# A change to a kernel

A Trainium2 kernel in raw Bass. Each change is traced through the code before it is run; then its result is given, and at the end why.

## The inputs

The reference program's inputs, by name, type and shape:

~~~text
x: float32 [8, 512, 512]
ctx_1024: float32 [8, 120, 512]
g_xattn: float32 [1]
g_ffn: float32 [1]
L0_xattn_Wq: float32 [512, 512]
L0_xattn_bq: float32 [512]
L0_xattn_Wk: float32 [512, 512]
L0_xattn_bk: float32 [512]
L0_xattn_Wv: float32 [512, 512]
L0_xattn_bv: float32 [512]
L0_xattn_We: float32 [8, 512, 512]
L0_xattn_be: float32 [8, 512]
L0_xattn_Wo: float32 [512, 512]
L0_xattn_bo: float32 [512]
L0_ffn_w_gate: float32 [512, 8]
L0_ffn_w_expert: float32 [512, 512]
L0_ffn_b_expert: float32 [512]
~~~

## The kernel

This version passes the check below. Parts that the changes do not touch are left out, as marked.

~~~python
from contextlib import ExitStack
import concourse.bass as bass
from concourse import mybir
F32 = mybir.dt.float32
F32R = mybir.dt.float32r
F16 = mybir.dt.float16
BF16 = mybir.dt.bfloat16
U32 = mybir.dt.uint32
ALU = mybir.AluOpType
ACT = mybir.ActivationFunctionType
AX = mybir.AxisListType
P = 128
B, S, D = 8, 512, 512
SK = 120
H, DK = 16, 32
NE = 8
CAP = 100
NT = S // P
NK = D // P
HJ = P // DK
# ... lines 21 to 26 left out
FFN_SCALE = 64.0
# ... lines 28 to 33 left out
NX = 4
STACK = 3 * DK + 1
NW = 4
ACT_STACKS = ((2, 0), (2, 1))
STACK_DMAS = 3 * HJ - len(ACT_STACKS)
FAR = 1.0e6
def build(nc, x, ctx, g_xattn, g_ffn, Wq, bq, Wk, bk, Wv, bv, We, be, Wo, bo, w_gate, w_expert, b_expert, out):
    assert x.shape == (B, S, D) and ctx.shape == (B, SK, D) and H * DK == D
    x_rows = x.rearrange("b (t p) d -> b p t d", p=P)
    out_rows = out.rearrange("b (t p) d -> b p t d", p=P)
    out_flat = out.rearrange("b s d -> (b s) d")
    k_scratch = nc.dram_tensor("k_scratch", (B, 3 * DK, HJ, NK * SK), F16, kind="Internal").ap()
    with ExitStack() as st:
        def sb(name, shape, dt):
            return st.enter_context(nc.sbuf_tensor(name, shape, dt))
        def sem(name):
            return st.enter_context(nc.semaphore(name))
        xb = sb("xb", [P, NX, NT, D], F32)
        wqT_hi = sb("wqT_hi", [P, NK, D], F16)
        wqT_lo = sb("wqT_lo", [P, NK, D], F16)
# ... lines 54 to 60 left out
        ident = sb("ident", [P, P], F32)
# ... lines 62 to 90 left out
        place_iota = sb("place_iota", [P, CAP], F32)
# ... lines 92 to 120 left out
        xn_hi = sb("xn_hi", [P, NK, NT, P], F16)
        xn_lo = sb("xn_lo", [P, NK, NT, P], F16)
# ... lines 123 to 128 left out
        xn = sb("xn", [P, NT, D], F32)
        xnT_hi = sb("xnT_hi", [P, NK, S], F16)
        xnT_lo = sb("xnT_lo", [P, NK, S], F16)
        k_stack = sb("k_stack", [P, 2, HJ, NK * SK], F16)
        q_hi = sb("q_hi", [P, NK, S], F16)
        q_lo = sb("q_lo", [P, NK, S], F16)
        q_stack = sb("q_stack", [P, HJ, NK, S], F16)
# ... lines 136 to 144 left out
        choice = sb("choice", [P, NT, NE], BF16)
        l_sum = sb("l_sum", [P, NT], F32)
        gate = sb("gate", [P, NT], F32)
        place_all = sb("place_all", [P, NT, NE], F32)
        place = sb("place", [P, NT], F32)
        place_hot = sb("place_hot", [P, NT, CAP], F32)
# ... lines 151 to 156 stand in the diff
        coef = sb("coef", [CAP, NE], F32)
        row_shift = sb("row_shift", [CAP, NE], F32)
        bias_coef = sb("bias_coef", [CAP, NE], F32)
        last_gate = sb("last_gate", [P, NT], F32)
        ps = st.enter_context(nc.psum_tensor("ps", [P, 8, 512], F32))
        quad = ps[:, 0:4, :]
# ... lines 163 to 170 left out
        s_wt = {n: [sem(f"s_{n}{i}") for i in range(NK)] for n in ("wkT", "wvT", "wqT", "woT")}
# ... lines 172 to 178 left out
        s_x = [sem(f"s_xload{i}") for i in range(NX)]
# ... lines 180 to 187 left out
        s_xth = sem("s_xth")
        s_xtl = sem("s_xtl")
# ... lines 190 to 195 left out
        s_ms = sem("s_ms")
# ... lines 197 to 199 left out
        s_rq = sem("s_rq")
        s_rsk = sem("s_rsk")
        s_rsh = sem("s_rsh")
        s_sc = sem("s_sc")
# ... lines 204 to 215 left out
        s_x1 = sem("s_x1")
        s_st = sem("s_st")
        s_bn2 = sem("s_bn2")
        s_mv2 = sem("s_mv2")
# ... lines 220 to 226 stand in the diff
        s_mgh = sem("s_mgh")
        s_mgl = sem("s_mgl")
# ... lines 229 to 242 left out
        s_en = sem("s_en")
        s_tb = sem("s_tb")
# ... lines 245 to 251 left out
        s_wehi = sem("s_wehi")
        s_welo = sem("s_welo")
        s_ga = [sem(f"s_ga{e}") for e in range(NE)]
        s_txn = sem("s_txn")
        s_tt = sem("s_tt")
        s_thi = sem("s_thi")
        s_tlo = sem("s_tlo")
        s_tmm = sem("s_tmm")
        s_to = sem("s_to")
        s_sca = sem("s_sca")
        s_x2h = sem("s_x2h")
        s_x2l = sem("s_x2l")
        s_lm = sem("s_lm")
# ... lines 265 to 469 left out
        def run(over, order):
            for r in over:
# ... lines 472 to 479 stand in the diff
            n = tail_uses.index((kind, i))
            if n < 2:
                e.wait_ge(s_tab, B - 1 - n)
                return
            kind, i = tail_uses[n - 2]
# ... lines 485 to 495 stand in the diff
            return g0_b if b == B - 3 else g1_b
        def turn_rows(e, dst, src, s):
            e.dma_start(dst.rearrange("p k (t s) -> p (k t) s", t=NT), src.rearrange("p k t s -> p (k t s)"),
# ... lines 499 to 501 left out
        def _(e):
            def load(dst, src, s):
                e.dma_start(dst, src).then_inc(s, 16)
            def w_view(w):
                return w.rearrange("(t p) d -> p t d", p=P)
            def load_tiles(n, w):
                for i in range(NK):
                    load(slots[slot_of[n]][:, i, :], w[i * P:(i + 1) * P, :], s_wt[n][i])
            load(bias_rows[0:NK, :], bq.rearrange("(t p) -> t p", p=P), s_bqk)
            load(bias_rows[NK:2 * NK, :], bk.rearrange("(t p) -> t p", p=P), s_bqk)
            load(bias_rows[2 * NK:3 * NK, :], bo.rearrange("(t p) -> t p", p=P), s_bqk)
# ... lines 513 to 527 left out
            for ex in range(NE):
# ... lines 529 to 537 left out
                load(slots[slot], w_view(We[ex]), s_raw[slot])
                if ex == 2:
                    load(xb[:, 1, :, :], x_rows[1], s_x[1])
            e.wait_ge(s_pt, last_turn["woT"])
            load(xb[:, 2, :, :], x_rows[2], s_x[2])
            def turn_x(b):
                e.wait_ge(s_q, 4 * b)
                e.wait_ge(s_px, b)
                e.wait_ge(s_xhi, 4 * b)
# ... lines 547 to 559 stand in the diff
                    if ok(r - 1):
                        e.wait_ge(s_st, 16 * r)
# ... lines 562 to 564 left out
                    if ok(r + 3):
                        load(xb[:, (r + 3) % NX, :, :], x_rows[r + 3], s_x[(r + 3) % NX])
                    else:
                        load(xb[:, (r + 3) % NX, :, :], w_expert.rearrange("(k p) n -> p k n", p=P), s_we)
                if ok(r + 1):
                    e.wait_ge(s_sc, 4 * (r + 1))
                    e.wait_ge(s_qhi, 4 * (r + 2))
                    for part, src in ((0, q_hi), (2, q_hi), (1, q_lo)):
                        if part == 1:
                            e.wait_ge(s_qlo, 4 * (r + 2))
# ... lines 575 to 589 stand in the diff
            def mm(out_, a, b, start=True, stop=True, **kw):
                return e.matmul(out_, a, b, start=start, stop=stop, **kw)
            def prepare(_, i):
                u = units[i]
                for s_, n in u["needs"] + u["free"]:
                    e.wait_ge(s_, n)
# ... lines 596 to 599 left out
            def parts3(bank, a_hi, a_lo, b_hi, b_lo, hi_wait=None, lo_wait=None, steps_of=slice(None)):
# ... lines 601 to 607 left out
            def scores(b, g):
                if g == 0:
                    e.wait_ge(s_setv, SETV - 2)
                    e.wait_ge(s_set, SET + 2)
                    e.wait_ge(s_rq, 16 * STACK_DMAS * (b + 1))
# ... lines 613 to 621 left out
                ins.then_inc(s_sc, 1)
            def weight_sums(b, g):
# ... lines 624 to 629 left out
                for j in range(HJ):
                    row = slice(j * DK, (j + 1) * DK)
# ... lines 632 to 634 left out
            def value_sums(b, g):
                if g:
                    e.wait_ge(s_num, 4 * b + g)
                for j in range(HJ):
                    row = slice(j * DK, (j + 1) * DK)
                    col = g * P + j * DK
                    ins = mm(num_b[row, :], v_all[:, b, col:col + DK], probs[:, g % 2, j, :])
                ins.then_inc(s_val, 1)
            def values(b, g):
                weight_sums(b, g)
                value_sums(b, g)
            def gate_mix(b, _):
                if b == 0:
                    e.wait_ge(s_pxe, 2)
                    for s_, n in made["gateT"]:
                        e.wait_ge(s_, n)
                    for k in range(NK):
# ... lines 652 to 664 stand in the diff
                        ins = mm(bank[k * DK:(k + 1) * DK, :], w[:, part, k, :], a[:, k, :], start=(i == 0), stop=(i == 2))
                return ins
            def route_x(b, _):
                e.wait_ge(s_xth, 16 * b)
                e.wait_ge(s_xtl, 16 * b)
                if ok(b - 2):
                    e.wait_ge(s_x1, 4 * (b - 1))
                if b == 0:
                    e.wait_ge(s_route, 2)
                elif b == 1:
                    e.wait_ge(s_qhi, 4)
                    e.wait_ge(s_qlo, 4)
                route3(g0_b, 0, xnT_hi, xnT_lo).then_inc(s_px, 1)
# ... lines 678 to 691 left out
            def q_begin(b, g):
                if g == 0:
                    if b == 0:
                        first_units_over(e)
                    e.wait_ge(s_xth, 16 * b)
                    e.wait_ge(s_xtl, 16 * b)
                    if ok(b - 2):
                        e.wait_ge(s_x1, 4 * (b - 1) - 1)
# ... lines 700 to 712 left out
            def q_end(b, g):
                q_steps(b, g, slice(6, 3 * NK)).then_inc(s_q, 1)
# ... lines 715 to 717 left out
            def max_scores(b, g):
# ... lines 719 to 723 left out
                for t in range(NT):
                    for j in range(HJ):
                        row = slice(j * DK, (j + 1) * DK)
                        ins = mm(quad[:, j, t * SK:(t + 1) * SK], q_hi[row, g, t * P:(t + 1) * P], k_hi[row, b, g, :])
                ins.then_inc(s_ms, 1)
# ... lines 729 to 737 left out
            def mix_steps(b, t, steps_of):
                tok = slice(t * P, (t + 1) * P)
# ... lines 740 to 742 left out
            def mix_begin(b, t):
# ... lines 744 to 749 left out
                else:
                    e.wait_ge(s_x1, 4 * b + t - 1)
# ... lines 752 to 757 left out
            def mix_low(b, t):
                mix_steps(b, t, slice(2 * NK, 3 * NK)).then_inc(s_mix, 1)
# ... lines 760 to 766 left out
            def places(b, _):
                e.wait_ge(s_ch, b + 1)
                e.wait_ge(s_plr, b)
                if b == B - 2:
                    e.wait_ge(s_x1, 4 * (B - 1))
# ... lines 772 to 780 left out
            def table_rows(b, _):
                e.wait_ge(s_en, b + 1)
                e.wait_ge(s_tab, b)
                if b < B - 3:
                    e.wait_ge(s_x1, 4 * (b + 1) + 3)
                elif b == B - 3:
                    e.wait_ge(s_x1, 4 * (B - 1))
# ... lines 788 to 792 left out
                ins.then_inc(s_tb, 1)
# ... lines 794 to 800 left out
            run(range(0, B - 1), [
# ... lines 802 to 809 left out
                (mix_middle, 0, 2), (mix_low, 0, 2), (mix_high, 0, 3), (scores, 1, 0), (mix_low, 0, 3),
            ])
            def row_turn(_, x_):
                e.wait_ge(s_txn, x_ + 1)
                tail_bank_free(e, "row", x_)
                for k in range(NK):
                    ins = e.transpose(tail_bank("row", x_)[:, k * P:k * P + CAP], row_n[:, x_ % 4, k * P:(k + 1) * P],
                                      ident[0:CAP, 0:CAP])
                ins.then_inc(s_tt, 1)
            def expert3(bank, hi, lo):
                steps = [(hi(k), b(k)) for k in range(NK) for b in (lambda k: wqT_hi[:, k, :], lambda k: wqT_lo[:, k, :])]
                steps += [(lo(k), wqT_hi[:, k, :]) for k in range(NK)]
                for i, (a, b) in enumerate(steps):
                    ins = mm(bank, a, b, start=(i == 0), stop=(i == len(steps) - 1))
                return ins
# ... lines 825 to 855 stand in the diff
        def _(e):
            def act(out_, in_, func=ACT.Copy, **kw):
                return e.activation(out_, in_, func, **kw)
            def store_k(half):
                for s_, n in last_k[half]:
                    e.wait_ge(s_, n)
                for part, src in enumerate((k_hi, k_hi, k_lo)):
                    for j in range(HJ):
                        bs = slice(half * HALF, (half + 1) * HALF)
                        e.dma_start(k_scratch[bs, part * DK:(part + 1) * DK, j, :].rearrange("b d s -> d b s"),
                                    src[j * DK:(j + 1) * DK, bs, :, :].rearrange("d b g s -> d b (g s)")
# ... lines 867 to 872 left out
            def x_hi(b, t):
                e.wait_ge(s_xn, 4 * b + t + 1)
                e.wait_ge(s_xth, 16 * (b - 1))
                act(xn_hi[:, :, t, :], xn[:, t, :].rearrange("p (k s) -> p k s", k=NK)).then_inc(s_xhi, 1)
# ... lines 877 to 899 left out
            def rden_high(b, _):
# ... lines 901 to 907 left out
            def attn_high(b, g):
# ... lines 909 to 912 left out
            def exp(b, g):
                if b == 0 and g == 0:
                    e.wait_ge(s_ws, NE - 1)
                e.wait_ge(s_sc, 4 * b + g + 1)
# ... lines 917 to 919 left out
            def q_high(b, g):
                e.wait_ge(s_q, 4 * b + g + 1)
                e.wait_ge(s_rq, 16 * STACK_DMAS * b)
                e.wait_ge(s_ms, 4 * b)
                act(q_hi[:, g, :], pair_b[g % 2], ACT.Identity, bias=bias_cols[:, g:g + 1]).then_inc(s_qhi, 1)
            def stack_q(b, i):
                part, j = ACT_STACKS[i]
                e.wait_ge(s_qhi, 4 * b + 4)
                e.wait_ge(s_sc, 4 * b)
                act(q_stack[part * DK:(part + 1) * DK, j, :, :],
                    q_hi[j * DK:(j + 1) * DK, :, :]).then_inc(s_rsk, 1)
# ... lines 931 to 939 left out
            def gate_exp(b, _):
                e.wait_ge(s_lsub, b + 1)
                act(l_exp[:, :, :], l_sub[:, :, :], ACT.Exp).then_inc(s_lexp, 1)
            def expert_high(b, _):
                if b == B - 1:
                    e.wait_ge(s_we, 16)
                    e.wait_ge(s_q, 4 * B)
                    act(wqT_hi[:, :, :], xb[:, B % NX, :, :], scale=FFN_SCALE).then_inc(s_wehi, 1)
# ... lines 948 to 952 left out
            def row_norm(_, x_):
                e.wait_ge(s_ga[x_], 16)
                e.wait_ge(s_row, 2)
                if x_ >= 4:
                    e.wait_ge(s_tt, x_ - 3)
# ... lines 958 to 977 stand in the diff
                (stack_q, 1, 0),
                (stack_q, 1, 1), late_unit(1), (x_hi, 2, 0), (x_hi, 2, 1), (shift_row, 1, 0), late_unit(2),
                (x_hi, 2, 2), (x_hi, 2, 3), late_unit(3), (exp, 1, 0), late_unit(4), late_unit(5),
            ])
            run(range(0, B - 1), [
                (exp, 0, 1), (value_out, 0, 0), (exp, 0, 2), (x_hi, 2, 0), (value_out, 0, 1), (x_hi, 2, 1),
                (route_x_out, 1, 0), (exp, 0, 3), (gate_mix_high, 0, 0), (q_high, 1, 0), (x_hi, 2, 2), (x_hi, 2, 3),
                (value_out, 0, 2), (value_out, 0, 3), (gate_exp, -1, 0),
                (q_high, 1, 1), (rden_high, 0, 0), (q_high, 1, 2), (attn_high, 0, 0), (attn_high, 0, 1),
                (attn_high, 0, 2), (attn_high, 0, 3), (q_high, 1, 3),
                (stack_q, 1, 0), (stack_q, 1, 1), (expert_high, 1, 0), (shift_row, 1, 0), (exp, 1, 0),
            ])
# ... lines 990 to 1001 stand in the diff
            e.memset(wgc[:, :, :], 0.0).then_inc(s_setv, 1)
            e.memset(den_sel[:, :, :], 0.0).then_inc(s_setv, 1)
# ... lines 1004 to 1007 left out
            for g in range(NK):
                e.tensor_tensor(head_sel[:, g, :].rearrange("p (j d) -> p j d", d=DK),
                                ident[:, g::DK].unsqueeze(2).to_broadcast([P, HJ, DK]),
                                ident[:, NK + g::DK].unsqueeze(2).to_broadcast([P, HJ, DK]),
                                ALU.add).then_inc(s_setv, 1)
            e.tensor_reduce(low_row[:, :], ident[:, :].rearrange("p (m o g) -> p o m g", o=2, g=NK)[:, 1, :, :],
# ... lines 1014 to 1016 left out
            e.tensor_reduce(gate_sum[:, :], ident[:, :].rearrange("p (k c) -> p c k", k=NK)[:, 0:2 * NE, :],
# ... lines 1018 to 1022 left out
            for part in (route_hi, route_lo):
                e.memset(part[:, :, :, :], 0.0).then_inc(s_setv, 1)
# ... lines 1025 to 1029 left out
            def stats1(b, t):
                e.wait_ge(s_x[b % NX], 16 * (b // NX + 1))
                if b:
                    e.wait_ge(s_mv1, 4 * b)
                e.bn_stats(bn_raw[:, 0, t, :], xb[:, b % NX, t, :]).then_inc(s_bn1, 1)
# ... lines 1035 to 1045 left out
            def normalise1(b, t):
# ... lines 1047 to 1050 left out
                e.tensor_scalar(xn[:, t, :], xb[:, b % NX, t, :], mv[:, b % 2, t, 0:1], rstd[:, b % 2, t:t + 1],
                                ALU.subtract, ALU.mult).then_inc(s_xn, 1)
            def x_lo(b, t):
                e.wait_ge(s_xhi, 4 * (b - 1) + t + 1)
                e.wait_ge(s_xtl, 16 * (b - 1))
                e.tensor_tensor(xn_lo[:, :, t, :], xn[:, t, :].rearrange("p (k s) -> p k s", k=NK),
                                xn_hi[:, :, t, :], ALU.subtract).then_inc(s_xlo, 1)
            for i in range(N_FIRST):
                prepare(0, i)
                if units[i]["done"] == made["wg_mean"]:
# ... lines 1061 to 1064 left out
                    e.scalar_tensor_tensor(out=route_lo[:, 0, :, 0:NE], in0=wgc[:, :, NE:2 * NE], scalar=GATE_SCALE,
                                           in1=route_hi[:, 0, :, 0:NE], op0=ALU.mult,
                                           op1=ALU.subtract).then_inc(s_route, 1)
# ... lines 1068 to 1076 left out
            def sum_low(_, __):
                e.wait_ge(s_sumh, 1)
                e.scalar_tensor_tensor(out=sum_lo[:, :, :], in0=w_sum[:, :, :], scalar=SUM_SCALE, in1=sum_hi[:, :, :],
                                       op0=ALU.mult, op1=ALU.subtract).then_inc(s_suml, 1)
# ... lines 1081 to 1092 left out
            def rden_low(b, _):
                e.wait_ge(s_rhi, b + 1)
                e.wait_ge(s_rec, b + 1)
                e.scalar_tensor_tensor(out=rden_both[:, :], in0=rden[:, :], scalar=low_row[:, 0:1],
                                       in1=rden_hi[:, :], op0=ALU.mult, op1=ALU.subtract).then_inc(s_rlo, 1)
            def divide(b, g):
                e.wait_ge(s_bc, 4 * b + g + 1)
                e.tensor_tensor(attn[:, g, :], (den_b, num_b)[g % 2], attn[:, g, :], ALU.mult).then_inc(s_at, 1)
            def x1_tile(b, t):
                e.wait_ge(s_mix, 4 * b + t + 1)
                e.wait_ge(s_xbias, b + 1)
                row = xb[:, b % NX, t, :]
                e.scalar_tensor_tensor(out=row, in0=pair_b[t % 2], scalar=1.0 / (ATTN_SCALE * MIX_SCALE), in1=row,
                                       op0=ALU.mult, op1=ALU.add).then_inc(s_x1, 1)
            def stats2(b, t):
                e.wait_ge(s_x1, 4 * b + t + 1)
                e.wait_ge(s_mv2, 4 * b)
                e.bn_stats(bn_raw[:, 1, t, :], xb[:, b % NX, t, :]).then_inc(s_bn2, 1)
            def moments2(b, _):
                if ok(b - 2):
                    e.wait_ge(s_en, b - 1)
# ... lines 1114 to 1116 left out
            def moment2(b, t):
                e.wait_ge(s_bn2, 4 * b + t + 1)
                e.bn_aggr(mv[:, 2 + b % 2, t, :], bn_raw[:, 1, t, :]).then_inc(s_mv2, 1)
            def normalise2(b, t):
# ... lines 1121 to 1123 left out
                e.tensor_scalar(xn[:, t, :], xb[:, b % NX, t, :], mv[:, 2 + b % 2, t, 0:1],
                                rstd[:, 2 + b % 2, t:t + 1], ALU.subtract, ALU.mult).then_inc(s_x2n, 1)
            def q_low(b, g):
                e.wait_ge(s_qhi, 4 * b + g + 1)
                e.scalar_tensor_tensor(out=q_lo[:, g, :], in0=pair_b[g % 2], scalar=bias_cols[:, g:g + 1],
                                       in1=q_hi[:, g, :], op0=ALU.add, op1=ALU.subtract).then_inc(s_qlo, 1)
            def maxima(b, g):
                e.wait_ge(s_ms, 4 * b + g + 1)
# ... lines 1132 to 1139 left out
            def wide(a):
                return a.unsqueeze(2).to_broadcast([P, NT, NE])
            def route_sum(b, _):
# ... lines 1143 to 1148 left out
            def logit_sum(b, _):
# ... lines 1150 to 1154 left out
            def logit_gap(b, _):
# ... lines 1156 to 1159 left out
                e.tensor_tensor(l_sub[:, :, :], l_dif[:, :, :], wide(rstd[:, 2 + b % 2, :]), ALU.mult).then_inc(s_lsub, 1)
            def choose(b, _):
                e.wait_ge(s_lsub, b + 1)
                flat = "p t e -> p (t e)"
                link(e.scalar_tensor_tensor(out=ranked[:, :, :].rearrange(flat), in0=l_sub[:, :, :].rearrange(flat),
                                            scalar=0.0, in1=rank8[:, :, :].rearrange(flat),
                                            op0=ALU.is_equal, op1=ALU.mult))
                link(e.tensor_reduce(top_rank[:, :], ranked[:, :, :], AX.X, ALU.max))
                link(e.tensor_tensor(choice[:, :, :], ranked[:, :, :], wide(top_rank[:, :]), ALU.is_equal))
                for t in range(NT):
                    nxt = base_cnt[:, b % 2, t + 1, :] if t + 1 < NT else base_cnt[:, (b + 1) % 2, 0, :]
                    ins = e.tensor_tensor(nxt, base_cnt[:, b % 2, t, :], choice[:, t, :], ALU.add)
# ... lines 1172 to 1175 left out
            def gate_value(b, _):
                e.wait_ge(s_lexp, b + 1)
                e.wait_ge(s_en, b)
                link(e.tensor_reduce(l_sum[:, :], l_exp[:, :, :], AX.X, ALU.add))
                e.reciprocal(gate[:, :], l_sum[:, :]).then_inc(s_gt, 1)
            def gate_mix_low(b, _):
                if b == 0:
                    e.wait_ge(s_mgh, 1)
# ... lines 1184 to 1194 stand in the diff
                pl = places_bank(b)[:, 0:NT * NE].rearrange("p (t e) -> p t e", e=NE)
# ... lines 1196 to 1211 stand in the diff
                flat = "p w e -> p (w e)"
                tab = table[:, :, :].rearrange(flat)
                e.tensor_tensor(tab, table_bank(b)[0:CAP, 0:NW * NE], tab, ALU.add).then_inc(s_tab, 1)
# ... lines 1215 to 1223 left out
            run(range(0, B - 1), [
                (logit_sum, -1, 0), (stats1, 2, 0), (stats1, 2, 1), (stats1, 2, 2), (stats1, 2, 3), (moments1, 2, 0),
                (add_table, -2, 0), (stats2, -1, 2), (stats2, -1, 3), (moments2, -1, 0),
                (normalise1, 2, 0), (normalise1, 2, 1), (normalise1, 2, 2), (normalise1, 2, 3),
                (logit_gap, -1, 0), (choose, -1, 0), (x_lo, 2, 0), (x_lo, 2, 1), (gate_mix_low, 0, 0), (q_low, 1, 0),
                (x_lo, 2, 2), (x_lo, 2, 3), (read_places, -1, 0),
                (reciprocal, 0, 0), (maxima, 1, 0), (rden_low, 0, 0), (q_low, 1, 1),
                (divide, 0, 0), (divide, 0, 1), (q_low, 1, 2), (divide, 0, 2), (divide, 0, 3), (maxima, 1, 1),
# ... lines 1232 to 1238 stand in the diff
                link(e.tensor_scalar(far[:, :], table[:, 0, :], 0.0, FAR, ALU.is_equal, ALU.mult))
                e.scalar_tensor_tensor(out=row_ix[:, :], in0=far[:, :], scalar=-1.0, in1=table[:, 0, :],
# ... lines 1241 to 1243 left out
                e.tensor_scalar(coef[:, :], table[:, 1, :], tanh_g[0:CAP, 1:2], 1.0 / FFN_SCALE,
                                ALU.mult, ALU.mult).then_inc(s_row, 1)
                e.tensor_scalar(bias_coef[:, :], table[:, 1, :], tanh_g[0:CAP, 1:2], None, ALU.mult).then_inc(s_row, 1)
# ... lines 1247 to 1254 stand in the diff
            def row_bias(_, x_):
                e.wait_ge(s_bex, 16)
                e.wait_ge(s_txn, x_ + 1)
                e.wait_ge(s_row, 4)
                e.scalar_tensor_tensor(out=rows[:, x_, :], in0=b_bc[0:CAP, :], scalar=bias_coef[:, x_:x_ + 1],
                                       in1=rows[:, x_, :], op0=ALU.mult, op1=ALU.add).then_inc(s_rb, 1)
            def row_out(_, x_):
                e.wait_ge(s_tmm, x_ + 1)
                e.wait_ge(s_rb, x_ + 1)
                e.scalar_tensor_tensor(out=rows[:, x_, :], in0=quad[0:CAP, x_ % 4, :], scalar=coef[:, x_:x_ + 1],
                                       in1=rows[:, x_, :], op0=ALU.mult, op1=ALU.add).then_inc(s_to, 1)
            def last_attn_low(b, g):
                e.wait_ge(s_ahi, 4 * b + g + 1)
                e.wait_ge(s_mix, 4 * b)
                e.wait_ge(s_pat, b)
                e.tensor_tensor(attn_lo[:, g, :], attn[:, g, :], attn_hi[:, g, :],
# ... lines 1271 to 1279 stand in the diff
                                       op0=ALU.is_lt, op1=ALU.mult).then_inc(s_lc, 1)
                e.wait_ge(s_lc, 1)
                e.tensor_scalar(last_gate[:, :], last_coef[:, :], tanh_g[:, 1:2], None, ALU.mult).then_inc(s_lc, 1)
                e.wait_ge(s_lc, 2)
                e.tensor_scalar(last_coef[:, :], last_gate[:, :], 1.0 / FFN_SCALE, None, ALU.mult).then_inc(s_lc, 1)
            def last_bias(b, t):
                e.wait_ge(s_bex, 16)
                e.wait_ge(s_x2n, t + 1)
                e.wait_ge(s_lc, 2)
                row = xb[:, b % NX, t, :]
                e.scalar_tensor_tensor(out=row, in0=b_bc[:, :], scalar=last_gate[:, t:t + 1], in1=row,
                                       op0=ALU.mult, op1=ALU.add).then_inc(s_lb, 1)
            def last_out(b, t):
                e.wait_ge(s_lm, t + 1)
                e.wait_ge(s_lb, t + 1)
                e.wait_ge(s_lc, 3)
                row = xb[:, b % NX, t, :]
# ... lines 1297 to 1320 stand in the diff
            n = [0]
            def made_const(ins):
                n[0] += 1
                ins.then_inc(s_set, 1)
            made_const(e.memset(ident[:, :], 0.0))
            e.wait_ge(s_set, 1)
            made_const(e.affine_select(out=ident[:, :], in_=ident[:, :], compare_op=ALU.not_equal, fill=1.0,
# ... lines 1328 to 1335 left out
            made_const(e.iota(place_iota[:, :], pattern=[[1, CAP]], base=1, channel_multiplier=0,
# ... lines 1337 to 1345 left out
            def rsqrt(done_mv, s_ve, s_rs, mean_var, tmp, dst, half_c):
                e.tensor_scalar(tmp, mean_var, EPS, None, ALU.add).then_inc(s_ve, 1)
                e.wait_ge(s_ve, done_mv)
                e.tensor_tensor(dst, tmp, half_c, ALU.pow).then_inc(s_rs, 1)
# ... lines 1350 to 1357 left out
            def rstd2(b, _):
                e.wait_ge(s_mv2, 4 * b + 4)
                e.wait_ge(s_en, max(0, b - 1))
                e.wait_ge(s_lsub, max(0, b - 1))
                rsqrt(b + 1, s_ve2, s_rs2, mv[:, 2 + b % 2, :, 1], veps[:, 2, :], rstd[:, 2 + b % 2, :], neg_half[:, :])
            def last_rstd2(b, half):
                t = slice(2 * half, 2 * half + 2)
                if half == 0:
                    e.wait_ge(s_en, b - 1)
                    e.wait_ge(s_lsub, b - 1)
                e.wait_ge(s_mv2, 4 * b + 2 * half + 2)
# ... lines 1369 to 1392 left out
            def attn_low(b, g):
# ... lines 1394 to 1396 left out
                e.tensor_tensor(attn_lo[:, g, :], attn[:, g, :], attn_hi[:, g, :],
                                ALU.subtract).then_inc(s_alo, 1)
            def add_bias(b, _):
                e.wait_ge(s_setv, SETV)
                e.wait_ge(s_xn, 4 * b + 4)
                for t in range(NT):
                    row = xb[:, b % NX, t, :]
                    ins = e.tensor_tensor(row, row, mix_bias[:, :], ALU.add)
# ... lines 1405 to 1412 left out
            clear_rows(0, 0)
            run(range(2, B - 2), batch)
# ... lines 1415 to 1421 stand in the diff
                    out=rows[:, x_, :], out_offset=None, in_=out_flat[0:(B - 1) * S, :],
                    in_offset=bass.IndirectOffsetOnAxis(ap=row_ix[:, x_:x_ + 1], axis=0),
# ... lines 1424 to 1454 left out
~~~

## The check

Each version is built for the chip and then run in the instruction-level simulator with its race detector on. The run must end, and the outputs must be finite and agree with the reference within bounds. A version can fail by a data race, a semaphore race, a deadlock, NaN or inf, wrong values, a read of memory that it has not written, or a refusal by the build. The simulator fills memory that was never written with NaN and refuses most reads of bytes that still belong to an earlier tile.

## Change 1, to the kernel above

~~~diff
--- before.py
+++ after.py
@@ -151,6 +151,13 @@
         token = sb("token", [P, NT], F32)
         entry = sb("entry", [P, NT, NW, NE], F32)
         row_n = xb[0:CAP, (B - 3) % NX, :, :]
+        def blocks(a):
+            return a.rearrange("p k s -> p (k s)").rearrange("p (n s) -> p n s", s=P)
+        row_parts = [a[:, :, :, :].rearrange("p k t s -> p (k t s)").rearrange("p (x c) -> p x c", c=D)
+                     for a in (xn_hi, xn_lo)]
+        row_turned = [blocks(q_stack[:, i, :, :]) for i in (0, 1)]
+        x2_parts = [q_stack[:, i, :, :] for i in (2, 3)]
+        x2_turned = [blocks(a[:, :, :]) for a in (q_hi, q_lo)]
         last_coef = sb("last_coef", [P, NT], F32)
         far = sb("far", [CAP, NE], F32)
         row_ix = sb("row_ix", [CAP, NE], U32)
@@ -220,7 +227,8 @@
         s_ve2 = sem("s_ve2")
         s_rs2 = sem("s_rs2")
         s_x2n = sem("s_x2n")
-        s_x2t = sem("s_x2t")
+        s_x2t = [sem("s_x2th"), sem("s_x2tl")]
+        s_rowt = [sem("s_rowth"), sem("s_rowtl")]
         s_route = sem("s_route")
         s_sd1 = sem("s_sd1")
         s_mg = sem("s_mg")
@@ -472,8 +480,7 @@
                 for step, ahead, arg in order:
                     if ok(r + ahead):
                         step(r + ahead, arg)
-        tail_uses = ([("row", i) for i in range(4)] + [("mix", i) for i in range(4)]
-                     + [("row", 4), ("x2", 0), ("row", 5), ("x2", 1), ("x2", 2), ("row", 6), ("x2", 3), ("row", 7)])
+        tail_uses = [("row", i) for i in range(4)] + [("mix", i) for i in range(4)]
         def tail_bank(kind, i):
             return pair_b[tail_uses.index((kind, i)) % 2]
         def tail_bank_free(e, kind, i):
@@ -485,11 +492,8 @@
             if kind == "row":
                 e.wait_ge(s_thi, i + 1)
                 e.wait_ge(s_tlo, i + 1)
-            elif kind == "mix":
+            else:
                 e.wait_ge(s_x1, 4 * (B - 1) + i + 1)
-            else:
-                e.wait_ge(s_x2h, i + 1)
-                e.wait_ge(s_x2l, i + 1)
         def places_bank(b):
             return den_b if b == B - 1 else g1_b if b == B - 2 else g0_b
         def table_bank(b):
@@ -547,13 +551,26 @@
                 turn_rows(e, xnT_hi, xn_hi, s_xth)
                 e.wait_ge(s_xlo, 4 * b)
                 turn_rows(e, xnT_lo, xn_lo, s_xtl)
+            def store_tiles(b, tiles):
+                for t in tiles:
+                    e.wait_ge(s_x1, 4 * b + t + 1)
+                    load(out_rows[b][:, t, :], xb[:, b % NX, t, :], s_st)
+            def turn_pairs(dst, src, ready, s_):
+                for pair in range(2):
+                    for part in range(2):
+                        e.wait_ge(ready[part][0], ready[part][1] + 2 * pair + 2)
+                        e.dma_start(dst[part][:, 8 * pair:8 * (pair + 1), :],
+                                    src[part].rearrange("p x c -> p (x c)")[:, 8 * P * pair:8 * P * (pair + 1)],
+                                    transpose=True).then_inc(s_[part], 16)
             first_units_over(e)
             for r in range(-1, B):
                 if ok(r + 1):
                     slot = (r + 1) % 2
                     e.wait_ge(s_sc, 4 * max(0, r))
                     load(k_stack[0:3 * DK, slot, :, :], k_scratch[r + 1], s_ks[slot])
-                if 1 <= r < B:
+                if r == B - 1:
+                    store_tiles(B - 2, (2, 3))
+                elif r >= 1:
                     e.wait_ge(s_x1, 4 * r)
                     load(out_rows[r - 1], xb[:, (r - 1) % NX, :, :], s_st)
                 if 0 <= r <= B - 3:
@@ -575,15 +592,20 @@
                         for j in range(HJ):
                             if (part, j) not in ACT_STACKS:
                                 load(q_stack[part * DK:(part + 1) * DK, j, :, :], src[j * DK:(j + 1) * DK, :, :], s_rq)
+                    if r == B - 2:
+                        store_tiles(r, (0, 1))
                     e.wait_ge(s_sh, r + 2)
                     load(q_stack[3 * DK:STACK, :, :, :].rearrange("o j g s -> o (j g) s"),
                          shift[:, :], s_rsh)
                 if ok(r + 2):
                     turn_x(r + 2)
+            e.wait_ge(s_sc, 4 * B)
+            turn_pairs(row_turned, row_parts, ((s_thi, 4), (s_tlo, 4)), s_rowt)
+            turn_pairs(x2_turned, x2_parts, ((s_x2h, 0), (s_x2l, 0)), s_x2t)
             for t in range(NT):
                 e.wait_ge(s_lo, t + 1)
                 load(out_rows[B - 1][:, t, :], xb[:, (B - 1) % NX, t, :], s_ls)
-            e.wait_ge(s_st, 16 * (B - 1))
+            e.wait_ge(s_st, 16 * (B - 2 + NT))
             e.wait_ge(s_ls, 16 * NT)
         @block.tensor
         def _(e):
@@ -652,13 +674,6 @@
                         ins = e.transpose(g0_b[:, k * NE:(k + 1) * NE], partT[0:NE, k * P:(k + 1) * P],
                                           ident[0:NE, 0:NE])
                     ins.then_inc(s_mg, 1)
-            def x2_turn(b, t):
-                e.wait_ge(s_x2n, t + 1)
-                tail_bank_free(e, "x2", t)
-                for k in range(NK):
-                    ins = e.transpose(tail_bank("x2", t)[:, k * P:(k + 1) * P], xn[:, t, k * P:(k + 1) * P],
-                                      ident[:, :])
-                ins.then_inc(s_x2t, 1)
             def route3(bank, part, hi, lo):
                 for i, (w, a) in enumerate(((route_hi, hi), (route_lo, hi), (route_hi, lo))):
                     for k in range(NK):
@@ -825,31 +840,36 @@
             def row_product(_, x_):
                 if x_ == 0:
                     e.wait_ge(s_wehi, 1)
-                    e.wait_ge(s_welo, 1)
+                    e.wait_ge(s_welo, 2)
                     e.wait_ge(s_ex, 4 * B)
-                e.wait_ge(s_thi, x_ + 1)
-                e.wait_ge(s_tlo, x_ + 1)
-                if x_ >= 4:
+                if x_ < 4:
+                    e.wait_ge(s_thi, x_ + 1)
+                    e.wait_ge(s_tlo, x_ + 1)
+                    tok = slice(x_ * P, (x_ + 1) * P)
+                    hi, lo = (lambda k: xnT_hi[:, k, tok]), (lambda k: xnT_lo[:, k, tok])
+                else:
+                    for s_ in s_rowt:
+                        e.wait_ge(s_, 16 * ((x_ - 4) // 2 + 1))
                     e.wait_ge(s_to, x_ - 3)
-                tok = slice((x_ % 4) * P, (x_ % 4 + 1) * P)
-                expert3(quad[:, x_ % 4, :], lambda k: xnT_hi[:, k, tok], lambda k: xnT_lo[:, k, tok]).then_inc(s_tmm, 1)
+                    hi, lo = ((lambda k, a=a: a[:, (x_ - 4) * NK + k, :]) for a in row_turned)
+                expert3(quad[:, x_ % 4, :], hi, lo).then_inc(s_tmm, 1)
             def last_product(_, t):
-                e.wait_ge(s_x2h, t + 1)
-                e.wait_ge(s_x2l, t + 1)
+                for s_ in s_x2t:
+                    e.wait_ge(s_, 16 * (t // 2 + 1))
                 e.wait_ge(s_to, t + 5)
-                tok = slice(t * P, (t + 1) * P)
-                expert3(quad[:, t, :], lambda k: q_hi[:, k, tok], lambda k: q_lo[:, k, tok]).then_inc(s_lm, 1)
+                hi, lo = ((lambda k, a=a: a[:, t * NK + k, :]) for a in x2_turned)
+                expert3(quad[:, t, :], hi, lo).then_inc(s_lm, 1)
             run([B - 1], [
                 (logits, -1, 0), (scores, 0, 1), (values, 0, 0), (table_rows, -2, 0), (scores, 0, 2), (values, 0, 1),
                 (places, -1, 0),
-                (scores, 0, 3), (weight_sums, 0, 2), (table_rows, -1, 0), (value_sums, 0, 2), (values, 0, 3),
+                (scores, 0, 3), (weight_sums, 0, 2), (table_rows, -1, 0), (weight_sums, 0, 3), (value_sums, 0, 2),
+                (value_sums, 0, 3),
                 (row_turn, 0, 0), (spread_rden, 0, 0), (spread_rden, 0, 1), (row_turn, 0, 1), (row_product, 0, 0),
                 (spread_rden, 0, 2), (spread_rden, 0, 3), (row_turn, 0, 2), (row_product, 0, 1), (row_turn, 0, 3),
                 (mix_high, 0, 0), (mix_low, 0, 0), (mix_high, 0, 1), (mix_low, 0, 1), (route_attn, 0, 0),
                 (mix_high, 0, 2), (mix_low, 0, 2), (logits, 0, 0), (mix_high, 0, 3), (mix_low, 0, 3),
-                (row_product, 0, 2), (row_turn, 0, 4), (x2_turn, 0, 0), (row_product, 0, 3), (row_turn, 0, 5),
-                (x2_turn, 0, 1), (row_product, 0, 4), (x2_turn, 0, 2), (row_turn, 0, 6), (row_product, 0, 5),
-                (x2_turn, 0, 3), (row_turn, 0, 7), (row_product, 0, 6), (places, 0, 0), (row_product, 0, 7),
+                (row_product, 0, 2), (row_product, 0, 3), (row_product, 0, 4), (row_product, 0, 5), (row_product, 0, 6),
+                (places, 0, 0), (row_product, 0, 7),
                 (last_product, 0, 0), (last_product, 0, 1), (last_product, 0, 2), (last_product, 0, 3),
             ])
         @block.scalar
@@ -958,20 +978,21 @@
                 act(row_n[:, x_ % 4, :], rows[:, x_, :], ACT.Identity, scale=table[:, 3, x_:x_ + 1],
                     bias=row_shift[:, x_:x_ + 1]).then_inc(s_txn, 1)
             def row_high(_, x_):
+                if x_ >= 4:
+                    e.wait_ge(s_xth, 16 * (B - 1))
+                    e.wait_ge(s_txn, x_ + 1)
+                    act(row_parts[0][0:CAP, x_ - 4, :], row_n[:, x_ % 4, :]).then_inc(s_thi, 1)
+                    return
                 e.wait_ge(s_tt, x_ + 1)
-                if x_ >= 4:
-                    e.wait_ge(s_tmm, x_ - 3)
-                elif x_ == 0:
+                if x_ == 0:
                     e.wait_ge(s_q, 4 * B)
                     e.wait_ge(s_px, B)
-                act(xnT_hi[:, :, (x_ % 4) * P:(x_ % 4) * P + CAP],
+                act(xnT_hi[:, :, x_ * P:x_ * P + CAP],
                     tail_bank("row", x_).rearrange("p (k s) -> p k s", k=NK)[:, :, 0:CAP]).then_inc(s_thi, 1)
             def x2_high(b, t):
-                e.wait_ge(s_x2t, t + 1)
-                e.wait_ge(s_rq, 16 * STACK_DMAS * B)
-                e.wait_ge(s_ms, 4 * B)
-                act(q_hi[:, :, t * P:(t + 1) * P],
-                    tail_bank("x2", t).rearrange("p (k s) -> p k s", k=NK)).then_inc(s_x2h, 1)
+                e.wait_ge(s_x2n, t + 1)
+                e.wait_ge(s_sc, 4 * B)
+                act(x2_parts[0][:, t, :], xn[:, t, :]).then_inc(s_x2h, 1)
             late_unit = lambda i: (prepare, 1, N_FIRST + i)
             run([-1], [
                 (q_high, 1, 0), (route_x_out, 1, 0), (sum_high, 1, 0), (q_high, 1, 1), (q_high, 1, 2), (q_high, 1, 3),
@@ -990,12 +1011,11 @@
             run([B - 1], [
                 (exp, 0, 1), (value_out, 0, 0), (gate_exp, -1, 0), (exp, 0, 2), (value_out, 0, 1),
                 (exp, 0, 3), (value_out, 0, 2), (value_out, 0, 3),
-                (row_norm, 0, 0), (rden_high, 0, 0), (row_high, 0, 0), (row_norm, 0, 1), (attn_high, 0, 0),
+                (rden_high, 0, 0), (row_norm, 0, 0), (row_high, 0, 0), (row_norm, 0, 1), (attn_high, 0, 0),
                 (attn_high, 0, 1), (row_high, 0, 1), (row_norm, 0, 2), (attn_high, 0, 2), (attn_high, 0, 3),
-                (row_high, 0, 2), (row_norm, 0, 3), (row_high, 0, 3), (row_norm, 0, 4), (row_norm, 0, 5),
-                (row_norm, 0, 6), (row_norm, 0, 7), (gate_exp, 0, 0),
-                (row_high, 0, 4), (x2_high, 0, 0), (row_high, 0, 5), (x2_high, 0, 1), (x2_high, 0, 2),
-                (row_high, 0, 6), (x2_high, 0, 3), (row_high, 0, 7),
+                (row_high, 0, 2), (row_norm, 0, 3), (row_high, 0, 3), (row_norm, 0, 4), (row_high, 0, 4),
+                (row_norm, 0, 5), (row_high, 0, 5), (row_norm, 0, 6), (row_high, 0, 6), (row_norm, 0, 7), (row_high, 0, 7),
+                (x2_high, 0, 0), (x2_high, 0, 1), (x2_high, 0, 2), (x2_high, 0, 3), (gate_exp, 0, 0),
             ])
         @block.vector
         def _(e):
@@ -1184,11 +1204,11 @@
                     e.tensor_tensor(route_lo[:, 1, :, NE:2 * NE],
                                     g0_b[:, 0:NK * NE].rearrange("p (k e) -> p k e", k=NK),
                                     route_hi[:, 1, :, NE:2 * NE], ALU.subtract).then_inc(s_mgl, 1)
-            def expert_low(b, _):
-                if b == B - 1:
-                    e.wait_ge(s_wehi, 1)
-                    e.scalar_tensor_tensor(out=wqT_lo[:, :, :], in0=xb[:, B % NX, :, :], scalar=FFN_SCALE,
-                                           in1=wqT_hi[:, :, :], op0=ALU.mult, op1=ALU.subtract).then_inc(s_welo, 1)
+            def expert_low(_, half):
+                e.wait_ge(s_wehi, 1)
+                k = slice(2 * half, 2 * half + 2)
+                e.scalar_tensor_tensor(out=wqT_lo[:, k, :], in0=xb[:, B % NX, k, :], scalar=FFN_SCALE,
+                                       in1=wqT_hi[:, k, :], op0=ALU.mult, op1=ALU.subtract).then_inc(s_welo, 1)
             def read_places(b, _):
                 e.wait_ge(s_pl, b + 1)
                 e.wait_ge(s_ch, b + 1)
@@ -1196,16 +1216,19 @@
                 e.tensor_tensor(place_all[:, :, :], pl, choice[:, :, :], ALU.mult).then_inc(s_plr, 1)
                 e.wait_ge(s_plr, b + 1)
                 link(e.tensor_reduce(place[:, :], place_all[:, :, :], AX.X, ALU.add))
-            def enter(b, _):
+            def enter_rows(b, _):
                 e.wait_ge(s_gt, b + 1)
                 e.wait_ge(s_tb, b)
-                for t in range(NT):
-                    e.tensor_scalar(place_hot[:, t, :], place_iota[:, :], place[:, t:t + 1], None, ALU.is_equal)
                 link(e.tensor_scalar(token[:, :], token_iota[:, :], float(b * S), None, ALU.add))
                 e.tensor_tensor(entry[:, :, 0, :], choice[:, :, :], wide(token[:, :]), ALU.mult)
                 e.tensor_tensor(entry[:, :, 2, :], choice[:, :, :], wide(mv[:, 2 + b % 2, :, 0]), ALU.mult)
                 e.tensor_tensor(entry[:, :, 3, :], choice[:, :, :], wide(rstd[:, 2 + b % 2, :]), ALU.mult)
-                e.tensor_tensor(entry[:, :, 1, :], choice[:, :, :], wide(gate[:, :]), ALU.mult).then_inc(s_en, 1)
+                e.tensor_tensor(entry[:, :, 1, :], choice[:, :, :], wide(gate[:, :]), ALU.mult)
+            def enter_places(b, _):
+                e.wait_ge(s_tb, b)
+                for t in range(NT):
+                    ins = e.tensor_scalar(place_hot[:, t, :], place_iota[:, :], place[:, t:t + 1], None, ALU.is_equal)
+                ins.then_inc(s_en, 1)
             def add_table(b, _):
                 e.wait_ge(s_tb, b + 1)
                 e.wait_ge(s_tab, b)
@@ -1232,7 +1255,7 @@
                 (q_low, 1, 3),
                 (maxima, 1, 2), (x1_tile, 0, 0), (maxima, 1, 3), (x1_tile, 0, 1),
                 (route_sum, 0, 0), (stats2, 0, 0), (stats2, 0, 1), (x1_tile, 0, 2),
-                (gate_value, -1, 0), (enter, -1, 0), (expert_low, 1, 0), (x1_tile, 0, 3),
+                (gate_value, -1, 0), (enter_rows, -1, 0), (enter_places, -1, 0), (x1_tile, 0, 3),
             ])
             def row_index(_, __):
                 e.wait_ge(s_tab, B - 1)
@@ -1247,8 +1270,11 @@
             def row_lo(_, x_):
                 e.wait_ge(s_thi, x_ + 1)
                 if x_ >= 4:
-                    e.wait_ge(s_tmm, x_ - 3)
-                tok = slice((x_ % 4) * P, (x_ % 4) * P + CAP)
+                    e.wait_ge(s_xtl, 16 * (B - 1))
+                    e.tensor_tensor(row_parts[1][0:CAP, x_ - 4, :], row_n[:, x_ % 4, :], row_parts[0][0:CAP, x_ - 4, :],
+                                    ALU.subtract).then_inc(s_tlo, 1)
+                    return
+                tok = slice(x_ * P, x_ * P + CAP)
                 bank = tail_bank("row", x_).rearrange("p (k s) -> p k s", k=NK)[:, :, 0:CAP]
                 e.tensor_tensor(xnT_lo[:, :, tok], bank, xnT_hi[:, :, tok],
                                 ALU.subtract).then_inc(s_tlo, 1)
@@ -1271,9 +1297,7 @@
                                 ALU.subtract).then_inc(s_alo, 1)
             def x2_lo(_, t):
                 e.wait_ge(s_x2h, t + 1)
-                tok = slice(t * P, (t + 1) * P)
-                e.tensor_tensor(q_lo[:, :, tok], tail_bank("x2", t).rearrange("p (k s) -> p k s", k=NK),
-                                q_hi[:, :, tok], ALU.subtract).then_inc(s_x2l, 1)
+                e.tensor_tensor(x2_parts[1][:, t, :], xn[:, t, :], x2_parts[0][:, t, :], ALU.subtract).then_inc(s_x2l, 1)
             def last_coefs(b, _):
                 e.wait_ge(s_gt, b + 1)
                 e.scalar_tensor_tensor(out=last_coef[:, :], in0=place[:, :], scalar=CAP + 0.5, in1=gate[:, :],
@@ -1297,24 +1321,23 @@
                 e.scalar_tensor_tensor(out=row, in0=quad[:, t, :], scalar=last_coef[:, t:t + 1], in1=row,
                                        op0=ALU.mult, op1=ALU.add).then_inc(s_lo, 1)
             run([B - 1], [
-                (logit_sum, -1, 0), (stats2, -1, 2), (stats2, -1, 3), (moments2, -1, 0), (logit_gap, -1, 0),
-                (choose, -1, 0), (gate_value, -1, 0), (add_table, -2, 0), (read_places, -1, 0),
-                (enter, -1, 0), (add_table, -1, 0), (row_index, 0, 0),
+                (logit_sum, -1, 0), (stats2, -1, 2), (stats2, -1, 3), (moments2, -1, 0), (expert_low, 0, 0),
+                (logit_gap, -1, 0), (choose, -1, 0), (gate_value, -1, 0), (add_table, -2, 0), (enter_rows, -1, 0),
+                (read_places, -1, 0), (enter_places, -1, 0), (expert_low, 0, 1), (add_table, -1, 0), (row_index, 0, 0),
                 (reciprocal, 0, 0), (rden_low, 0, 0), (row_lo, 0, 0), (divide, 0, 0), (divide, 0, 1), (row_lo, 0, 1),
-                (last_attn_low, 0, 0), (last_attn_low, 0, 1), (divide, 0, 2), (divide, 0, 3), (row_bias, 0, 0),
-                (row_out, 0, 0), (last_attn_low, 0, 2), (last_attn_low, 0, 3), (row_lo, 0, 2), (row_bias, 0, 1),
-                (row_out, 0, 1), (row_lo, 0, 3), (row_bias, 0, 2),
-                (x1_tile, 0, 0), (stats2, 0, 0), (moment2, 0, 0), (row_bias, 0, 3),
-                (x1_tile, 0, 1), (stats2, 0, 1), (moment2, 0, 1), (route_sum, 0, 0),
+                (last_attn_low, 0, 0), (last_attn_low, 0, 1), (divide, 0, 2), (divide, 0, 3), (last_attn_low, 0, 2),
+                (last_attn_low, 0, 3), (row_lo, 0, 2), (row_bias, 0, 0), (row_out, 0, 0), (row_lo, 0, 3),
+                (row_bias, 0, 1), (row_out, 0, 1), (row_lo, 0, 4), (row_bias, 0, 2),
+                (x1_tile, 0, 0), (stats2, 0, 0), (moment2, 0, 0), (row_lo, 0, 5), (row_bias, 0, 3),
+                (x1_tile, 0, 1), (stats2, 0, 1), (moment2, 0, 1), (route_sum, 0, 0), (row_lo, 0, 6),
                 (x1_tile, 0, 2), (stats2, 0, 2), (moment2, 0, 2), (logit_sum, 0, 0),
-                (normalise2, 0, 0), (normalise2, 0, 1), (x1_tile, 0, 3), (stats2, 0, 3), (moment2, 0, 3),
-                (row_bias, 0, 4), (row_out, 0, 2), (normalise2, 0, 2), (normalise2, 0, 3), (logit_gap, 0, 0),
-                (choose, 0, 0), (row_lo, 0, 4), (x2_lo, 0, 0), (row_out, 0, 3), (row_lo, 0, 5), (x2_lo, 0, 1),
-                (gate_value, 0, 0), (row_bias, 0, 5), (row_out, 0, 4), (x2_lo, 0, 2), (row_lo, 0, 6), (row_bias, 0, 6),
-                (row_out, 0, 5), (x2_lo, 0, 3), (row_lo, 0, 7), (row_bias, 0, 7), (row_out, 0, 6),
-                (read_places, 0, 0), (last_coefs, 0, 0), (last_bias, 0, 0), (row_out, 0, 7), (last_bias, 0, 1),
-                (last_out, 0, 0), (last_bias, 0, 2), (last_out, 0, 1), (last_bias, 0, 3), (last_out, 0, 2),
-                (last_out, 0, 3),
+                (normalise2, 0, 0), (normalise2, 0, 1), (row_lo, 0, 7), (x1_tile, 0, 3), (stats2, 0, 3), (moment2, 0, 3),
+                (x2_lo, 0, 0), (x2_lo, 0, 1), (row_bias, 0, 4), (row_out, 0, 2), (normalise2, 0, 2), (normalise2, 0, 3),
+                (row_out, 0, 3), (x2_lo, 0, 2), (x2_lo, 0, 3), (row_bias, 0, 5), (logit_gap, 0, 0), (choose, 0, 0),
+                (row_out, 0, 4), (gate_value, 0, 0), (row_bias, 0, 6), (row_out, 0, 5), (row_bias, 0, 7),
+                (row_out, 0, 6), (read_places, 0, 0), (last_coefs, 0, 0), (last_bias, 0, 0), (row_out, 0, 7),
+                (last_bias, 0, 1), (last_out, 0, 0), (last_bias, 0, 2), (last_out, 0, 1), (last_bias, 0, 3),
+                (last_out, 0, 2), (last_out, 0, 3),
             ])
         @block.gpsimd
         def _(e):
@@ -1415,7 +1438,7 @@
             run([B - 2], [(rstd2, -1, 0)] + attn_lows + [(add_bias, 1, 0)])
             run([B - 1], [(rstd2, -1, 0)])
             e.wait_ge(s_clr, 1)
-            e.wait_ge(s_st, 16 * (B - 1))
+            e.wait_ge(s_st, 16 * (B - 2 + NT))
             e.wait_ge(s_row, 1)
             def gather(x_):
                 e.indirect_dma_start(
~~~

### Trace

1. Hunks in order.
 - Views: `row_parts` over `xn_hi`/`xn_lo`, `row_turned` over `q_stack` heads 0 and 1, `x2_parts` over heads 2 and 3, `x2_turned` over `q_hi`/`q_lo`.
 - Semaphores: `s_x2t` becomes a pair and `s_rowt` is a new pair.
 - `tail_uses` shrinks to row 0-3 and mix 0-3; the `x2` branch of `tail_bank_free` goes.
 - Sync: `store_tiles` stores batch B-2 by tiles on `s_st`; `turn_pairs` issues DMA transposes; the final wait becomes `16 * (B - 2 + NT)`.
 - PE: `x2_turn` is removed; `row_product` and `last_product` read the new buffers; `s_welo` is now 2; the last order changes.
 - ACT: `row_high` for x_ >= 4 and `x2_high` write untransposed halves; order changes.
 - DVE: `expert_low` is halved, `enter` split, `row_lo`/`x2_lo` moved; order changes.
 - Pool: the gather waits for the new `s_st` count.

2. Does `s_st` reach 160? With B = 8, the branch `elif r >= 1` runs for r = 1..6 and stores batches 0..5: 96. `store_tiles(6, (0, 1))` at r = 6 adds 32 and `store_tiles(6, (2, 3))` at r = 7 adds 32. The total is 160 = 16*(8-2+4). The in-loop `e.wait_ge(s_st, 16 * r)` runs for r <= 5, just after the r-th store and before the next, so it also waits for everything issued. Each tile store waits `s_x1` at 25..28. The gather of `out_flat[0:(B-1)*S]` therefore has all its rows.

3. Can the sync queue block at tiles 0 and 1 before the shift load at r = 6? It needs `x1_tile(6, 1)`, which needs mix tiles 0 and 1. On PE the printed order places mix tile 2 before `(scores, 1, 0)`, the user of the shift row; tile 3's low part comes after. DVE has `(maxima, 1, 3), (x1_tile, 0, 1)`, neither needing the shift. Tiles 2 and 3 are stored only after the shift load. No cycle.

4. Shapes of the turns. `xn_hi` flattens to 4*4*128 = 2048 columns, so `row_parts` is [128, 4, 512]. Pair 0 is columns 0..1023 into blocks 0..7, and pair 1 is 1024..2047 into 8..15. Block n takes columns n*128..; row x_ = 6, k = 3 is block 2*4+3 = 11, matching `(x_ - 4) * NK + k`. F16 to SBUF from the SP queue with 128 partitions suits the Trainium skill's DMA page: HWDGE only, 2-byte dtype. All printed transposes are issued from sync; that leaves no second printed transposing stream.

5. Are partitions 100..127 of `row_parts` unwritten? `act(row_parts[0][0:CAP, ...])` covers 100 rows, but `x_hi` wrote all 128 partitions for earlier batches, and `x_lo` did the same for `xn_lo`. They are finite and reach only output rows 100..127, while `row_out` reads `quad[0:CAP, ...]`. Closed.

6. Overwrites. `row_high` waits `s_xth` at 16*(B-1) = 112: the turns are for b = 1..7, as `x_hi(b)` waiting 16*(b-1) shows, so 112 is all of them. `row_lo` does likewise with `s_xtl`. For `q_stack`, both sync and `x2_high` wait `s_sc` at 32, after the last scores. For `q_hi`/`q_lo`, scores wait `s_rq` at all stack DMAs, and `max_scores(7, ...)` precedes scores on PE, where the skill's tensor page has MATMULs complete in program order. Closed.

7. `row_norm` for x_ >= 4 waits `s_tt` at 1..4, and `row_turn` still runs for 0..3, so those counts are reached. `row_high(4)` waits `s_txn` 5 before reading `row_n`, and `row_lo` waits `s_thi`.

8. `enter_rows` has no increment at its end; `enter_places` increments `s_en` after the entry writes on the same in-order DVE queue. `place` is finished by `link` in `read_places`, which precedes `enter_places` in both orders. `gate` is guarded by `s_gt`. `expert_low` runs twice in the last round, giving `s_welo` 2; `s_wehi` itself follows `s_q` 32, so the old `wqT_lo` readers are done.

9. Deadlock in the tail? `row_product(4)` needs `s_to` 1, and `row_out(0)` needs `s_tmm` 1; both come earlier. `row_turned` pair 0 needs `s_tlo` 6; `row_lo(5)` precedes `x1_tile(7, 1)`. Pair 1 needs `row_lo(7)`, before `x1_tile(7, 3)`. `row_high(4..7)` on ACT needs, through `row_norm`, gathers, `s_row` 2 and earlier turns. `x2_lo(3)` precedes `logit_gap`, and `gate_exp` follows `x2_high(3)`. `places(7)` follows product 6, which needs `s_to` 3, and `choose` precedes `row_out(4)`. No cycle in the printed waits.

10. Semaphore counts of the new turns. Each `s_[part]` receives two DMAs:
`transpose=True).then_inc(s_[part], 16)` for pair 0 and pair 1.
The reader waits a partial total: `e.wait_ge(s_, 16 * ((x_ - 4) // 2 + 1))`, which is 16 for x_ = 4, 5 and 32 for 6, 7. Can pair 1 be in flight while pair 0 is? Between them sync waits only `s_thi` 8 and `s_tlo` 8. Those follow `row_high(6), row_high(7)` and `row_lo(6), row_lo(7)`, whose printed waits are `s_xth`, `s_xtl`, `s_txn` and `s_thi`. None depends on `s_rowt`, or on a product that waits for it: `row_norm(7)` needs `s_tt` 4 only.

11. So with gathers and ACT ahead, pair 1 can issue before pair 0 has landed. The skill's DMA page says a DMA adds its 16 as separate increments from engines finishing independently, and two DMAs in flight on one semaphore can fill each other's count. It asks for one semaphore per in-flight slot. Could sharing the sync queue order them? The same page denies completion order by queue. Hence `s_rowt >= 16` can be met by a mixture of the two increments.

12. The same for `s_x2t`: pair 0 waits `s_x2h` 2 and pair 1 waits 4, while `last_product` waits 16 then 32. `normalise2(7, 2)` and `(7, 3)` follow `row_out(2)`, needing `s_tmm` 3, not the last products. Pair 1 is again free to overlap pair 0. By contrast, `s_wt`, `s_ga` and `s_x` elsewhere are separate semaphores per tile, row or slot, and `s_ls` is waited only at its total.

13. Weighing. Values, counts, capacity and wait cycles close on printed lines. The remaining fault is the shared completion semaphore of paired transposes, met first at `row_product(4)` waiting 16 on `s_rowt`. It is a wait that different increments can meet, whatever the data happens to be, so a detector should report it before any value is compared. The doubt is whether the detector treats two DMAs of one queue as ordered. Forecast: semaphore race.

Verdict before the run: it fails with a semaphore race (chance of passing: 22 in 100).

### Result

The version failed with a semaphore race.

~~~text
SemaphoreRace: PE (I-4217) waits for semaphore $190 s_rowth >= 16, which can be met by SP (I-328) (incremented it to 16) and also by SP (I-332) (incremented it to 32): on hardware the wait may pass after either.
~~~

## Trying a fix

Steps 10 and 11 found this: I-328 and I-332 are the `s_rowth` transposes of pairs 0 and 1, reaching 16 and 32, and PE's wait for 16 accepts either. Step 12 names the twin, `s_x2t`. Indexing by pair, waited at its full 32, cures both.

~~~diff
--- before.py
+++ after.py
@@ -228,6 +228,6 @@
         s_rs2 = sem("s_rs2")
         s_x2n = sem("s_x2n")
-        s_x2t = [sem("s_x2th"), sem("s_x2tl")]
-        s_rowt = [sem("s_rowth"), sem("s_rowtl")]
+        s_x2t = [sem(f"s_x2t{i}") for i in range(2)]
+        s_rowt = [sem(f"s_rowt{i}") for i in range(2)]
         s_route = sem("s_route")
         s_sd1 = sem("s_sd1")
@@ -562,5 +562,5 @@
                         e.dma_start(dst[part][:, 8 * pair:8 * (pair + 1), :],
                                     src[part].rearrange("p x c -> p (x c)")[:, 8 * P * pair:8 * P * (pair + 1)],
-                                    transpose=True).then_inc(s_[part], 16)
+                                    transpose=True).then_inc(s_[pair], 16)
             first_units_over(e)
             for r in range(-1, B):
@@ -849,12 +849,10 @@
                     hi, lo = (lambda k: xnT_hi[:, k, tok]), (lambda k: xnT_lo[:, k, tok])
                 else:
-                    for s_ in s_rowt:
-                        e.wait_ge(s_, 16 * ((x_ - 4) // 2 + 1))
+                    e.wait_ge(s_rowt[(x_ - 4) // 2], 32)
                     e.wait_ge(s_to, x_ - 3)
                     hi, lo = ((lambda k, a=a: a[:, (x_ - 4) * NK + k, :]) for a in row_turned)
                 expert3(quad[:, x_ % 4, :], hi, lo).then_inc(s_tmm, 1)
             def last_product(_, t):
-                for s_ in s_x2t:
-                    e.wait_ge(s_, 16 * (t // 2 + 1))
+                e.wait_ge(s_x2t[t // 2], 32)
                 e.wait_ge(s_to, t + 5)
                 hi, lo = ((lambda k, a=a: a[:, t * NK + k, :]) for a in x2_turned)
~~~

Each pair semaphore gets exactly two increments of 16, from its high and low transposes, and every reader waits for 32. Neither DMA can be missing at that total, and the other pair has its own semaphore. The number of semaphores stays the same, and no DMA moves, so no new wait cycle appears. The remaining risk is a second fault in the reordered tail, likely in buffer reuse that rests partly on left-out lines. Chance of passing: 80 in 100.

The patched version passed the check.

The run confirms that the patched version passes the check; it was not run on a chip. It shows nothing of `s_x2t` alone, since no run tested that hunk by itself. The patch cures the fault: each pair's count is now waited for at its total. It gives up no overlap, for both products already waited for the high and the low part, and pair 1 may still be in flight beside pair 0.

## Why change 1 failed

The rule is in the message and in the Trainium skill's DMA page: the engines of a DMA finish independently, so two DMAs in flight on one semaphore can fill each other's count. A partial count then names neither of them.

Before the change no such count stood here: rows 4 to 7 and the x2 tiles were turned by PE, and the products waited for compute increments on `s_thi`, `s_tlo`, `s_x2h` and `s_x2l`.

By that page a chip is exposed too: PE could read blocks of `row_turned` not yet written by pair 0. Not run on a chip.

The trace in hindsight. Steps 10 and 11 decided it.

Too narrow: step 10, "`row_norm(7)` needs `s_tt` 4 only". Its printed lines also wait for `s_ga[x_]` at 16 and `s_row` at 2; no printed line makes either depend on `s_rowt`, so the conclusion stands.

The result settles step 13's doubt for this wait: the increments of these two DMAs of one queue are not taken as ordered. It names only `s_rowth`; the race on `s_x2t` is likely. The patched version keeps the rest of the change, so steps 2 to 9 passed over no fault that the check shows. Steps 8 and 9 rested partly on left-out lines, such as the body of `link` and the first lines of `normalise2`.

To carry over. When several DMAs increment one semaphore and a consumer waits for part of the total, check that every increment which the wait does not count is ordered after that wait, or after the increments which it counts. Otherwise give each part that is waited for its own semaphore, waited for at its full count.
